# A change to a kernel

A Trainium2 kernel in raw Bass. Each change is traced through the code before it is run; then its result is given, and at the end why.

## The inputs

From the reference program:

~~~python
kernel_name = 'mk_decoder_preln_d1_seqx_r2_3ebc81'
~~~

The reference program's inputs, by name, type and shape:

~~~text
x: float32 [4, 2048, 512]
ctx_1024: float32 [4, 77, 512]
L0_attn_log_dt: float32 [64]
L0_attn_log_Lambda_real: float32 [64]
L0_attn_Lambda_imag: float32 [64]
L0_attn_V: complex64 [64, 64]
L0_attn_Vinv: complex64 [64, 64]
L0_xattn_Wq: float32 [512, 512]
L0_xattn_Wk: float32 [512, 512]
L0_xattn_Wv: float32 [512, 512]
L0_xattn_Wo: float32 [512, 512]
L0_ffn_W_exp: float32 [512, 2048]
L0_ffn_b_exp: float32 [2048]
L0_ffn_up_weights: float32 [11, 1024, 2, 2]
L0_ffn_up_bias: float32 [2048]
L0_ffn_down_weights: float32 [11, 1024, 2, 2]
L0_ffn_W_con: float32 [2048, 512]
L0_ffn_b_con: float32 [512]
L0_ffn_down_bias: float32 [512]
~~~

## The kernel

This version passes the check below. Parts that the changes do not touch are left out, as marked.

~~~python
import concourse.bass as bass
from concourse import mybir
from contextlib import ExitStack
import math
def decoder_layer(nc, x, ctxT, log_dt, log_re, lam_im, vt, vinv, wqT, wkT, wvT, woT, wexpT, bexp, upbias,
                  lo_up, lo_dn, hi_up, hi_dn, wcon, bcon, dbias, ident_in, out):
    F32, F32R, I32 = mybir.dt.float32, mybir.dt.float32r, mybir.dt.int32
    ALU = mybir.AluOpType
    ACT = mybir.ActivationFunctionType
    AX = mybir.AxisListType
    P = 128
    NB, S, D = x.shape
    HS = vt.shape[0]
    L = ctxT.shape[2] // x.shape[0]
    HID = wexpT.shape[0]
    NH = 16
    HD = D // NH
    KC = D // P
    HPC = P // HD
    CK = HPC * L
    KP = (CK + 2) // 3
    CKP = 3 * KP
    NJ = KC * 3
    V_AT = [0, 2 * HD, 5 * HD, 9 * HD]
    MC = HID // P
    LOS = 7
    HIS = 4
    LOW = lo_up.shape[1]
    GT = 512
    FOLD = 16
    T = GT // P
    NG = NB * S // GT
    GB = S // GT
    XW = D + 1
    XP = D + 2
    EPS = 1e-5
    SCALE = 1.0 / math.sqrt(HD)
    MAGIC = 1.5 * 2.0 ** 23
    C1, C2 = 6.28125, 0.001934051513671875
    C3 = 2 * math.pi - C1 - C2
    PI_CLAMP = 3.1415925
    LN2_HI, LN2_LO = 0.693145751953125, 1.428606765330187e-06
    EXP_SERIES = [1.0 / math.factorial(k) for k in range(7, 0, -1)]
    EXP_MAX = 87.0
    x_g = x.rearrange("t (g p) d -> g p t d", p=P)
    x1_d = nc.dram_tensor("x1_scratch", [NB * S, D], F32).ap()
    x2_d = nc.dram_tensor("x2_scratch", [NB * S, D], F32).ap()
    x1_st = x1_d.rearrange("(t g p) d -> g p t d", t=NB, p=P)
    x1_ld = x1_d.rearrange("(g t p) d -> g p t d", t=T, p=P)
    x2_g = x2_d.rearrange("(g t p) d -> g p t d", t=T, p=P)
    out_g = out.rearrange("b s d -> (b s) d").rearrange("(g t p) d -> g p t d", t=T, p=P)
    kt_d = nc.dram_tensor("kt_scratch", [2, P, KC, NB * L], F32).ap()
    v_d = nc.dram_tensor("v_scratch", [2, L, NB, D], F32).ap()
    wu_d = nc.dram_tensor("wu_scratch", [MC, P, D], F32).ap()
    wd_d = nc.dram_tensor("wd_scratch", [MC, P, D], F32).ap()
# ... lines 56 to 59 left out
        def __init__(self, at):
            self.at = at
        def put(self, name, shape, dt):
            size = 4 * math.prod(shape[1:])
            t = nc.alloc_sbuf_tensor_at(name, shape, dt, offset=self.at)
            self.at += -(-size // 32) * 32
            return t
    keep = Region(base)
    ident = keep.put("ident", [P, P], F32)
    up_b = keep.put("up_b", [P, MC], F32)
    st = keep.put("st", [P, T, 6], F32)
    msum = keep.put("msum", [P, T], F32)
# ... lines 72 to 89 left out
    rl = r1.put("rl", [P, NB, P], F32R)
    xu = r1.put("xu", [P, MC, XP], F32)
    yd_at = r1.at
    yd = r1.put("yd", [P, MC, D], F32)
    wgd = r1.put("wgd", [P, LOW], F32)
    wgu_at = r1.at
    wgu = r1.put("wgu", [P, LOW], F32)
    tmp_at = r1.at
    tu = r1.put("tu", [P, 2, 4, XP], F32)
    td = r1.put("td", [P, 2, 3, D], F32)
    hiw = r1.put("hiw", [P, 2, HIS, MC // 2, 4], F32)
    be = r1.put("be", [P, MC], F32)
    ub = r1.put("ub", [P, MC], F32)
    assert r1.at <= nc.sbuf_usable_end
    rs = Region(after_x0)
# ... lines 105 to 121 left out
    rf = Region(wgu_at)
    fold = rf.put("fold", [P, FOLD, D], F32)
    assert rf.at <= tmp_at + 4 * (8 * XP + 6 * D)
    r2 = Region(after_keep)
# ... lines 126 to 135 left out
    ql = r2.put("ql", [P, KC, GT], F32R)
    kh = r2.put("kh", [P, 2, KC, CK], F32R)
    kl = r2.put("kl", [P, 2, KC, CK], F32R)
    assert r2.at <= yd_at
    es = [r2.put(f"es{i}", [P, KC, CKP], F32) for i in range(2)]
# ... lines 141 to 188 left out
    tdn = wgd[:, lo_at[LOS - 1]:lo_at[LOS]]
    with ExitStack() as ctx:
        def sem(name):
            return ctx.enter_context(nc.semaphore(name))
        ps = ctx.enter_context(nc.psum_tensor("ps", [P, 8, 512], F32))
# ... lines 194 to 202 left out
        lo_step, tup_ready, tdn_ready = sem("lo_step"), sem("tup_ready"), sem("tdn_ready")
        xu_pe, bup_pe, bup_back = sem("xu_pe"), sem("bup_pe"), sem("bup_back")
# ... lines 205 to 209 left out
        s5_done, x1_ready = sem("s5_done"), sem("x1_ready")
        up_mul, up_add = sem("up_mul"), sem("up_add")
        dn_q, dn_p, dn_a, dn_b = sem("dn_q"), sem("dn_p"), sem("dn_a"), sem("dn_b")
        fold_pe = sem("fold_pe")
        fold_out = [sem("fold_out_act"), sem("fold_out_dve")]
        fold_stored = [sem(f"fold_stored{i}") for i in range(4)]
        upb_ready = sem("upb_ready")
# ... lines 217 to 219 left out
        k_zero, v_zero, k_loaded, v_loaded = sem("k_zero"), sem("v_zero"), sem("k_loaded"), sem("v_loaded")
# ... lines 221 to 232 left out
        LN_STEPS = 4
        P_SLOT = {2: 0, 3: 4, 0: 14, 1: 21}
        O_SLOT = {2: 3, 3: 7, 0: 18, 1: 20}
        X_SLOT = (9, 11, 17, 19)
        V_SLOT = (8, 10, 12, 13)
        Q_SLOT = 24
        SLOT_GROUP = [-1] * 3 + [-2] + [-1] * 3 + [-2] + [-1, 1, -1, 1, -1, -1] + [0] * 3 + [1, -1, 1, -1] + [0] * 3 + [1] * 4
        SLOTS, HI_SLOTS = 28, 24
        hi_slot = lambda n: n - sum(o < n for o in O_SLOT.values())
        STEPS = MC + KC
        def after(eng, s, n):
            if not (isinstance(n, int) and n == 0):
                eng.wait_ge(s, n)
        class Link:
            def __init__(self, eng, s, n=0):
                self.eng, self.s, self.n = eng, s, n
            def __call__(self, ins, meanwhile=None):
                self.n = self.n + 1
                ins.then_inc(self.s, 1)
                if meanwhile:
                    meanwhile()
                self.eng.wait_ge(self.s, self.n)
        class Slots:
            def __init__(self, s, per):
                self.s, self.per, self.last = s, per, per - 1
            def start(self):
                self.last -= self.per
            def done(self, ins, n):
                ins.then_inc(self.s, n - self.last)
                self.last = n
        def attn_loop(eng, body):
            inside = lambda g: lambda d: 0 <= g + d < NG
            for g in (0, 1):
                body(g, inside(g))
            with eng.Fori(2, NG - 2) as g:
                body(g, lambda d: True)
            for g in range(NG - 2, NG + 2):
                body(g, inside(g))
# ... lines 271 to 278 left out
        assert [(h, c) for h, _, _, c, _ in pieces] == [(0, 0), (1, 0), (1, 1), (2, 1), (2, 2), (3, 2)]
        def split3(pe, bank, parts, first=True, last=True):
            n = 3 * len(parts)
            i = 0
            for ah, al, bh, bl in parts:
                for a, b in ((ah, bh), (ah, bl), (al, bh)):
                    mm = pe.matmul(bank, a, b, start=first and i == 0, stop=last and i == n - 1)
                    i += 1
            return mm
        def pair(m, i, d):
            if m == 0:
                return 4 * i + 2 * d, 4 * i + 2 * d + 1, 2 * i + d
            if m == 1:
                return 4 * i + d, 4 * i + d + 2, 2 * i + d
            if m == 2:
                return i + 8 * d, i + 8 * d + 4, i + 4 * d
            return i + 4 * d, i + 4 * d + 8, i + 4 * d
        def s5_loop(eng, body, between=lambda m: None):
            for m in range(HIS):
                between(m)
                if m == 0:
                    body(0, 0, 0, True, True)
                with eng.Fori(1 if m == 0 else 0, GB if m < HIS - 1 else GB - 2) as i:
                    body(GB * m + i, m, i, True, True)
            body(NG - 2, HIS - 1, GB - 2, True, False)
            body(NG - 1, HIS - 1, GB - 1, False, False)
        def stored(sp, s, g):
            sp.wait_ge(s, (g + 1) * 16)
        block = ctx.enter_context(nc.Block())
        @block.sync
        def _(sp):
# ... lines 310 to 318 left out
            for q in range(4):
                sp.dma_start(xu[:, 4 * q:4 * q + 4, 0:D], wexp_v[:, 4 * q:4 * q + 4, :]).then_inc(xu_loaded[q], 16)
                if q == 0:
                    sp.dma_start(xa[:, 0, :, :], x_g[0]).then_inc(x_loaded, 16)
            sp.dma_start(be[:, :], bexp).then_inc(bias_loaded, 16)
            sp.dma_start(ub[:, :], upbias).then_inc(bias_loaded, 16)
            sp.dma_start(ident[:, :], ident_in).then_inc(ident_loaded, 16)
            sp.dma_start(hiw[:, 0, :, :, :], hi_up).then_inc(hiw_loaded, 16)
            sp.dma_start(hiw[:, 1, :, :, :], hi_dn).then_inc(hiw_loaded, 16)
            yd_v = wcon.rearrange("(c p) n -> p c n", p=P)
            def load_yd(q):
                sp.dma_start(yd[:, 4 * q:4 * q + 4, :], yd_v[:, 4 * q:4 * q + 4, :]).then_inc(yd_loaded, 16)
            def load_x(g):
                sp.wait_ge(x_loaded, 16 * g)
                sp.dma_start(xa[:, g, :, :], x_g[g]).then_inc(x_loaded, 16)
# ... lines 334 to 349 left out
            def s5_store(g):
                sp.wait_ge(x1_ready, KC * g + KC)
                sp.dma_start(x1_st[g], xa[:, g % 4, :, :]).then_inc(x1_stored, 16)
                stored(sp, x1_stored, g)
# ... lines 354 to 361 left out
                    after(sp, x1_loaded, n * 16)
                    sp.dma_start(x1[:, n, :, :], x1_ld[n]).then_inc(x1_loaded, 16)
            sp.dma_start(wq_raw[:, :, :], rows(wqT)).then_inc(wq_loaded, 16)
            def store_fold(half, d):
                for j in range(4):
                    for out in fold_out:
                        sp.wait_ge(out, 8 * half + 2 * j + 2)
                    four = slice(4 * j, 4 * j + 4)
                    sp.dma_start(d[four].rearrange("m p n -> p m n"), fold[:, four, :]).then_inc(fold_stored[j], 16)
            def load_k(b):
                for hl, t in ((0, kh), (1, kl)):
                    for h in range(HPC):
                        sp.dma_start(raw(t[h * HD:(h + 1) * HD, b % 2, :, h * L:(h + 1) * L]),
                                     kt_d[hl, h * HD:(h + 1) * HD, :, b * L:(b + 1) * L]).then_inc(k_loaded, 16)
            def load_v(b):
                for hl, t in ((0, vh), (1, vl)):
                    for h, r, n, c, at in pieces:
                        to = V_AT[c] + h * HD
                        src = v_d[hl, r:r + n, b, :].rearrange("k (f n) -> k f n", f=KC)
                        sp.dma_start(raw(t[at:at + n, :, to:to + HD]),
                                     src[:, :, h * HD:(h + 1) * HD]).then_inc(v_loaded, 16)
            def load_x1(g):
                sp.wait_ge(x1_loaded, g * 16)
                sp.dma_start(x1[:, g % 4, :, :], x1_ld[g]).then_inc(x1_loaded, 16)
            store_fold(0, wu_d)
            load_x1(2)
            sp.wait_ge(k_zero, 1)
            load_k(0)
            store_fold(1, wd_d)
            sp.wait_ge(v_zero, 1)
            load_v(0)
            sp.dma_start(wo_raw[:, :, :], rows(woT)).then_inc(wo_loaded, 16)
            sp.wait_ge(k_loaded, 16 * 2 * HPC)
            load_k(1)
            load_x1(3)
            def store_x2(g):
                sp.wait_ge(dve_slot, SLOTS * g + O_SLOT[3] + 1)
                sp.dma_start(x2_g[g - 2], x1[:, (g + 2) % 4, :, :]).then_inc(x2_stored, 16)
                sp.wait_ge(x2_stored, (g - 1) * 16)
            def turn(g):
                sp.wait_ge(x1_loaded, g * 16 + 32)
                store_x2(g)
                sp.dma_start(x1[:, (g + 2) % 4, :, :], x1_ld[g + 2]).then_inc(x1_loaded, 16)
            for b in range(NB):
                g = GB * b
                if b == 0:
                    turn(2)
                    turn(3)
                    continue
                turn(g)
                if b < NB - 1:
                    sp.wait_ge(s_done, T * g)
                    load_k(b + 1)
                sp.wait_ge(pe_slot, SLOTS * g + V_SLOT[-1] + 1)
                load_v(b)
                if b < NB - 1:
                    with sp.Fori(1, GB) as i:
# ... lines 419 to 423 left out
            def load_w(ms):
                for m in ms:
                    for t, d in ((wu_raw, wu_d), (wd_raw, wd_d)):
                        sp.dma_start(t[m][:, :], d[m]).then_inc(w_loaded[m], 16)
            store_x2(NG - 2)
# ... lines 429 to 444 left out
            def store_out(g):
                sp.wait_ge(out_ready, T * g + T)
                sp.dma_start(out_g[g], x2[:, g % 2, :, :]).then_inc(out_stored, 16)
                stored(sp, out_stored, g)
# ... lines 449 to 453 left out
            store_out(NG - 1)
        @block.gpsimd
        def _(pool):
            nc.gpsimd.memset(rh[:, :, :].bitcast(F32), 0.0)
            nc.gpsimd.memset(rl[:, :, :].bitcast(F32), 0.0).then_inc(r_zero, 1)
            link = Link(pool, lo_step)
            def paths(w, up, loaded, ready, stages=range(1, LOS)):
                pool.wait_ge(loaded, 16)
                for s in stages:
                    n = 2 ** s
# ... lines 464 to 467 left out
                    else:
                        new = new.rearrange("p (h o) -> p h o", o=2)
                        old = old.unsqueeze(2).broadcast_to([P, MC * n, 2])
                    ins = nc.gpsimd.tensor_tensor(new, new, old, ALU.mult)
                    if s < LOS - 1:
                        link(ins)
                    else:
                        ins.then_inc(ready, 1)
            paths(wgu, True, lo_loaded[0], tup_ready)
            nc.gpsimd.memset(mhalf[:, :], -0.5).then_inc(half_ready, 1)
            def rsqrt(n, read, count):
                after(pool, read, count)
                pool.wait_ge(half_ready, 1)
                pool.wait_ge(ln_var, n + 1)
                nc.gpsimd.tensor_tensor(rstd[:, :], var_e[:, :], mhalf[:, :], ALU.pow).then_inc(ln_pow, 1)
                pool.wait_ge(ln_pow, n + 1)
                nc.gpsimd.tensor_tensor(nmr[:, :], nmean[:, :], rstd[:, :], ALU.mult).then_inc(ln_ready, 1)
            rsqrt(0, xn1_ready, 0)
            rsqrt(1, xn1_ready, T)
            pool.wait_ge(yd_loaded, 16 * 4)
            def body(g, m, i, more, ahead):
                md = HIS - 1 - m
                after(pool, dn_b, 2 * g)
                after(pool, dn_a, 2 * g)
                pool.wait_ge(hiw_loaded, 32)
                for d in range(2):
                    ca, cb, q = pair(md, i, d)
                    nc.gpsimd.tensor_tensor(td[:, d, 1, :], yd[:, cb, :],
                                            hiw[:, 1, md, q, 2:3].broadcast_to([P, D]), ALU.mult).then_inc(dn_p, 1)
                pool.wait_ge(dn_p, 2 * g + 2)
                pool.wait_ge(dn_q, 2 * g + 2)
                if ahead:
                    rsqrt(g + 2, xn1_ready, T * (g + 2))
                for d in range(2):
                    ca, cb, q = pair(md, i, d)
                    nc.gpsimd.tensor_tensor(yd[:, ca, :], td[:, d, 0, :], td[:, d, 1, :], ALU.add).then_inc(dn_a, 1)
                for d in range(2 if more else 1):
                    ca, cb, q = pair(m, i, d)
                    for o, c in ((0, ca), (1, cb)):
                        pool.wait_ge(up_mul, 8 * g + 4 * d + 4)
                        pool.wait_ge(bup_back, 1)
                        nc.gpsimd.tensor_tensor(xu[:, c, 0:XW], tu[:, d, 2 * o, 0:XW], tu[:, d, 2 * o + 1, 0:XW],
                                                ALU.add).then_inc(up_add, 1)
            def down_paths(m):
                if m:
                    stages = {1: range(1, LOS - 2), 2: [LOS - 2], 3: [LOS - 1]}[m]
                    paths(wgd, False, lo_loaded[1], tdn_ready, stages)
            s5_loop(pool, body, down_paths)
            rsqrt(NG, xn1_ready, T * NG)
            pool.wait_ge(fold_pe, MC)
            pool.wait_ge(upb_ready, 1)
            nc.gpsimd.memset(kh[:, :, :, :].bitcast(F32), 0.0)
            nc.gpsimd.memset(kl[:, :, :, :].bitcast(F32), 0.0).then_inc(k_zero, 1)
            pool.wait_ge(fold_pe, 2 * MC)
            nc.gpsimd.memset(vh[:, :, :].bitcast(F32), 0.0)
            nc.gpsimd.memset(vl[:, :, :].bitcast(F32), 0.0)
            for e in es:
                z = nc.gpsimd.memset(e[:, :, CK:CKP], 0.0)
            z.then_inc(v_zero, 1)
            pool.wait_ge(v_zero, 1)
            def norm(g, has):
                if not has(0):
                    return
                if has(1):
                    rsqrt(NG + 1 + g, xn2_ready, g + 1)
                for t in range(T):
                    pool.wait_ge(rinv_ready, T * g + t + 1)
                    e = es[t % 2][:, :, 0:CK].rearrange("p f (h k) -> p f h k", k=L)
                    r = rinv[:, t % 2, :].rearrange("p (f h) -> p f h", f=KC)
                    for f in range(KC):
                        mul = nc.gpsimd.tensor_tensor(e[:, f], e[:, f], r[:, f].unsqueeze(2).broadcast_to([P, HPC, L]), ALU.mult)
                    mul.then_inc(p_ready, 1)
            attn_loop(pool, norm)
            rsqrt(2 * NG, xn2_ready, NG)
            pool.wait_ge(ob_loaded, 32)
            nc.gpsimd.tensor_tensor(ob[:, :], ob[:, :], ob2[:, :], ALU.add).then_inc(ob_ready, 1)
            pool.wait_ge(ob_ready, 1)
            def bias(g, more):
                pool.wait_ge(xn3_ready, g + 1)
                for t in range(T):
                    add = nc.gpsimd.tensor_tensor(x2[:, g % 2, t, :], x2[:, g % 2, t, :], ob[:, :], ALU.add)
                add.then_inc(x2b_ready, 1)
                if more:
                    rsqrt(2 * NG + 1 + g, xn3_ready, g + 1)
            with pool.Fori(0, NG - 1) as g:
                bias(g, True)
            bias(NG - 1, False)
        @block.scalar
        def _(act):
            A = nc.scalar.activation
# ... lines 558 to 561 left out
            def apply_tile(xs, xn, t):
                return A(xn[:, t, :], xs[:, t, :], ACT.Identity, bias=nmr[:, t:t + 1], scale=rstd[:, t:t + 1])
            def apply(xs, xn, ready):
                for t in range(T):
                    ins = apply_tile(xs, xn, t)
                ins.then_inc(ready, 1)
            def apply1(g):
                act.wait_ge(ln_ready, g + 1)
                after(act, t1_done, KC * g)
                for t in range(T):
                    apply_tile(xa[:, g % 4], xn1, t).then_inc(xn1_ready, 1)
            def hi1_piece(g, c):
                act.wait_ge(t1_done, KC * g + c + 1)
                A(xt1h[:, g % 2, c, :], ps[:, c, :], ACT.Copy).then_inc(hi1_done, 1)
            def hi1(g):
                for c in range(KC):
                    hi1_piece(g, c)
# ... lines 579 to 594 left out
            for c in range(0, MC, 2):
                act.wait_ge(xu_pe, c + 1)
                A(xu[:, c, 0:D], ps[:, 4 + c % 4, :], ACT.Copy).then_inc(xu_back[0], 1)
                n = c // 2 - (MC // 2 - 1 - KC)
                if 0 <= n < KC:
                    hi1_piece(0, n)
            apply1(1)
            act.wait_ge(v_stored, 32)
            act.wait_ge(hiw_loaded, 32)
            act.wait_ge(xu_back[1], MC // 2)
            act.wait_ge(bup_back, 1)
            def body(g, m, i, more, ahead):
                if more:
                    after(act, s5_done, KC * g)
                    hi1(g + 1)
                for d in range(2):
                    after(act, up_add, 4 * g)
                    ca, cb, q = pair(m, i, d)
                    for o in range(2):
                        A(tu[:, d, 2 * o, 0:XW], xu[:, ca, 0:XW], ACT.Copy, scale=hiw[:, 0, m, q, 2 * o:2 * o + 1]).then_inc(up_mul, 1)
                        A(tu[:, d, 2 * o + 1, 0:XW], xu[:, cb, 0:XW], ACT.Copy, scale=hiw[:, 0, m, q, 2 * o + 1:2 * o + 2]).then_inc(up_mul, 1)
                if ahead:
                    apply1(g + 2)
            s5_loop(act, body)
            act.wait_ge(up_add, 4 * NG)
            act.wait_ge(dn_a, 2 * NG)
            act.wait_ge(dn_b, 2 * NG)
            def fold_piece(n):
                act.wait_ge(fold_pe, n + 1)
                if n >= FOLD:
                    act.wait_ge(fold_stored[n % FOLD // 4], 16)
                A(fold[:, n % FOLD, :], ps[:, n % 8, :], ACT.Copy).then_inc(fold_out[0], 1)
            def apply2(g):
                act.wait_ge(ln_ready, NG + g + 1)
                apply(x1[:, g % 4], xn2, xn2_ready)
            for n in range(0, MC, 2):
                fold_piece(n)
                if n == 6:
                    apply2(0)
            for c in range(KC):
                act.wait_ge(pre_pe, c + 1)
                A(xt2h[:, c, :], ps[:, 4 + c, :], ACT.Copy).then_inc(pre_hi, 1)
            act.wait_ge(wq_loaded, 16)
            A(wqh[:, :, :], wq_raw[:, :, :], ACT.Copy).then_inc(wq_hi, 1)
            for n in range(MC, 2 * MC, 2):
                fold_piece(n)
            for c in range(KC):
                act.wait_ge(pre_pe, KC + c + 1)
                A(qh[:, c, :], ps[:, 4 + c, :], ACT.Copy).then_inc(pre_hi, 1)
            for j in range(4):
                act.wait_ge(fold_stored[j], 16 * 2)
            def apply3(g):
                act.wait_ge(ln_ready, 2 * NG + g + 1)
                apply(x2[:, g % 2], xn3, xn3_ready)
            def split_w(m):
                act.wait_ge(w_loaded[m], 32)
                A(wuh[m][:, :], wu_raw[m][:, :], ACT.Copy).then_inc(w_hi, 1)
                A(wdh[m][:, :], wd_raw[m][:, :], ACT.Copy).then_inc(w_hi, 1)
            his = Slots(act_hi, HI_SLOTS)
            def attn_act(g, has):
                his.start()
                if isinstance(g, int) and g == NG + 1:
                    for c in range(KC):
# ... lines 658 to 661 left out
                def hi(out, n):
                    act.wait_ge(pe_slot, SLOTS * g + n + 1)
                    bank = ps[:, 4 + n % 4, :]
                    if len(out.shape) == 3:
                        bank = bank[0:KP].rearrange("p (j n) -> p j n", j=4)
                    his.done(A(out, bank, ACT.Copy), hi_slot(n))
                def hi_p(t, d):
                    if has(d):
                        for q in range(3):
                            hi(pth[:, 4 * q:4 * q + 4, t * P:(t + 1) * P], P_SLOT[t] + q)
                def hi_x(c):
                    if has(1):
                        hi(xt2h[:, c, :], X_SLOT[c])
                def hi_v(f):
                    if has(-1):
                        hi(aoh[:, f, :], V_SLOT[f])
                def hi_q(o):
                    if has(1):
                        hi(qh[:, o, :], Q_SLOT + o)
                def exp(t):
                    if has(0):
                        act.wait_ge(e_ready, T * g + t + 1)
                        e = es[t % 2][:, :, 0:CK]
                        A(e, e, ACT.Exp, scale=SCALE).then_inc(exp_done, 1)
# ... lines 686 to 688 left out
                if has(1):
                    apply2(g + 1)
                hi_v(0)
                hi_x(0)
# ... lines 693 to 714 left out
            def up_hi(g, k, n_gelu, m):
                bank = ps[:, 4 + (k + 2) % 4, :]
                act.wait_ge(pe_step, STEPS * g + k + 3)
                A(bank, bank, ACT.Gelu, bias=up_b[:, m:m + 1]).then_inc(act_gelu, 1)
                act.wait_ge(act_gelu, MC * g + n_gelu + 3)
                A(gth[:, m % 4, :], bank, ACT.Copy).then_inc(act_step, 1)
# ... lines 721 to 739 left out
            with act.Fori(1, NG - 1) as g:
                ffn_act(g, False)
            ffn_act(NG - 1, True)
        @block.vector
        def _(dve):
            V = nc.vector
            col = lambda k: sm[:, k:k + 1]
            link = Link(dve, ln_step)
            def exp(k, w, to):
                x, n, r, p, two = (sm[:, j:j + w] for j in (k, 20, 22, 24, 26))
                link(V.tensor_scalar(x, x, EXP_MAX, -EXP_MAX, ALU.min, ALU.max))
                link(V.tensor_scalar(n, x, 1.0 / math.log(2.0), MAGIC, ALU.mult, ALU.add))
                link(V.tensor_scalar(n, n, MAGIC, None, ALU.subtract))
                V.tensor_scalar(two.bitcast(I32), n, 127.0, 2.0 ** 23, ALU.add, ALU.mult)
                link(V.scalar_tensor_tensor(r, n, -LN2_HI, x, ALU.mult, ALU.add))
                link(V.scalar_tensor_tensor(r, n, -LN2_LO, r, ALU.mult, ALU.add))
                link(V.tensor_scalar(p, r, EXP_SERIES[0], None, ALU.mult))
                for c in EXP_SERIES[1:]:
                    link(V.scalar_tensor_tensor(p, p, c, r, ALU.add, ALU.mult))
                link(V.scalar_tensor_tensor(sm[:, to:to + w], p, 1.0, two, ALU.add, ALU.mult))
            dve.wait_ge(s5_loaded, 80)
            exp(0, 2, 3)
            link(V.tensor_scalar(col(7), col(2), col(3), None, ALU.mult))
            link(V.tensor_scalar(col(8), col(7), 1.0 / (2 * math.pi), MAGIC, ALU.mult, ALU.add))
            link(V.tensor_scalar(col(8), col(8), MAGIC, None, ALU.subtract))
            link(V.scalar_tensor_tensor(col(9), col(8), -C1, col(7), ALU.mult, ALU.add))
# ... lines 766 to 777 left out
            link(V.tensor_tensor(col(15), col(14), col(14), ALU.mult))
            link(V.tensor_scalar(col(15), col(15), -2.0, 1.0, ALU.mult, ALU.add))
            V.tensor_tensor(col(16), col(6), col(15), ALU.mult)
            link(V.tensor_tensor(col(17), col(6), col(13), ALU.mult))
            link(V.tensor_scalar(col(18), col(17), -1.0, None, ALU.mult))
            V.tensor_scalar(t0[:, :], vi[:, :], col(18), None, ALU.mult)
            link(V.tensor_scalar(t1[:, :], vr[:, :], col(17), None, ALU.mult))
            V.scalar_tensor_tensor(avr[:, :], vr[:, :], col(16), t0[:, :], ALU.mult, ALU.add)
            link(V.scalar_tensor_tensor(avi[:, :], vi[:, :], col(16), t1[:, :], ALU.mult, ALU.add))
            V.tensor_scalar(avn[:, :], avi[:, :], -1.0, None, ALU.mult).then_inc(s5_dve, 1)
            setup_steps = link.n
            def spread(xs, tiles):
                for t in tiles:
                    ins = V.bn_stats(st[:, t, :], xs[:, t, :])
                return ins
            def moments(n, others=(None,) * 4):
                link = Link(dve, ln_step, setup_steps + LN_STEPS * n + 1)
                if others[0]:
                    others[0]()
                dve.wait_ge(ln_step, setup_steps + LN_STEPS * n + 1)
                after(dve, ln_ready, n)
                V.tensor_tensor(msum[:, :], st[:, :, 1], st[:, :, 4], ALU.add)
                V.tensor_tensor(nsq[:, :], st[:, :, 1], st[:, :, 4], ALU.subtract)
                link(V.tensor_tensor(sq[:, :], st[:, :, 2], st[:, :, 5], ALU.add), others[1])
                V.tensor_scalar(nmean[:, :], msum[:, :], -0.5, None, ALU.mult)
                link(V.tensor_tensor(nsq[:, :], nsq[:, :], nsq[:, :], ALU.mult), others[2])
                link(V.scalar_tensor_tensor(sq[:, :], nsq[:, :], D / 4, sq[:, :], ALU.mult, ALU.add), others[3])
                V.tensor_scalar(var_e[:, :], sq[:, :], 1.0 / D, EPS, ALU.mult, ALU.add).then_inc(ln_var, 1)
            def stats(n, xs, *others):
                spread(xs, range(T)).then_inc(ln_step, 1)
                moments(n, *others)
            def stats1(g, *others):
                dve.wait_ge(x_loaded, 16 * g + 16)
                stats(g, xa[:, g % 4], *others)
# ... lines 812 to 831 left out
            def lo1_piece(g, c):
                dve.wait_ge(hi1_done, KC * g + c + 1)
                sub(xt1l[:, g % 2, c, :], ps[:, c, :], xt1h[:, g % 2, c, :]).then_inc(lo1_done, 1)
            def lo1(g):
                for c in range(KC):
                    lo1_piece(g, c)
            for c in range(1, MC, 2):
                dve.wait_ge(xu_pe, c + 1)
                V.tensor_copy(xu[:, c, 0:D], ps[:, 4 + c % 4, :]).then_inc(xu_back[1], 1)
                n = c // 2
                if n == 2:
# ... lines 843 to 851 left out
            dve.wait_ge(bup_pe, 1)
            V.tensor_copy(xu[:, :, D], ps[:, 4, 0:MC]).then_inc(bup_back, 1)
            dve.wait_ge(hiw_loaded, 32)
            dve.wait_ge(yd_loaded, 16 * 4)
            def body(g, m, i, more, ahead):
                md = HIS - 1 - m
                def product(d, r):
                    ca, cb, q = pair(md, i, d)
                    mul = V.tensor_scalar(td[:, d, 2 * r, :], yd[:, ca, :], hiw[:, 1, md, q, r:r + 1], None, ALU.mult)
                    if r == 1:
                        mul.then_inc(dn_q, 1)
                products = [lambda d=d, r=r: product(d, r) for d in range(2) for r in range(2)]
                after(dve, dn_a, 2 * g)
                after(dve, dn_b, 2 * g)
                if ahead:
                    stats1(g + 2, products)
                else:
                    for p in products:
                        p()
                for d in range(2):
                    ca, cb, q = pair(md, i, d)
                    dve.wait_ge(dn_p, 2 * g + d + 1)
                    dve.wait_ge(dn_q, 2 * g + d + 1)
                    V.scalar_tensor_tensor(yd[:, cb, :], yd[:, cb, :], hiw[:, 1, md, q, 3:4], td[:, d, 2, :],
                                           ALU.mult, ALU.add).then_inc(dn_b, 1)
                if more:
                    lo1(g + 1)
                for c in range(KC):
                    dve.wait_ge(s5_done, KC * g + c + 1)
                    xs = xa[:, g % 4, :, c * P:(c + 1) * P]
                    V.tensor_tensor(xs, xs, ps[:, 4 + c, :].rearrange("p (t n) -> p t n", t=T), ALU.add).then_inc(x1_ready, 1)
            s5_loop(dve, body)
            ca, cb, q = pair(HIS - 1, GB - 1, 1)
            dve.wait_ge(up_mul, 8 * NG)
            dve.wait_ge(bup_back, 1)
            for o, c in ((0, ca), (1, cb)):
                V.tensor_tensor(xu[:, c, 0:XW], tu[:, 1, 2 * o, 0:XW], tu[:, 1, 2 * o + 1, 0:XW], ALU.add).then_inc(up_add, 1)
            def spread2(g, tiles):
                if tiles[0] == 0:
                    dve.wait_ge(x1_loaded, 16 * g + 16)
                ins = spread(x1[:, g % 4], tiles)
                if tiles[-1] == T - 1:
                    ins.then_inc(ln_step, 1)
            def moments2(g):
                moments(NG + g)
            spread2(0, range(T))
            moments2(0)
            dve.wait_ge(up_add, 4 * NG)
            V.tensor_tensor(up_b[:, :], xu[:, :, D], ub[:, :], ALU.add).then_inc(upb_ready, 1)
            dve.wait_ge(dn_a, 2 * NG)
            def fold_piece(n):
                dve.wait_ge(fold_pe, n + 1)
                if n >= FOLD:
                    dve.wait_ge(fold_stored[n % FOLD // 4], 16)
                V.tensor_copy(fold[:, n % FOLD, :], ps[:, n % 8, :]).then_inc(fold_out[1], 1)
            for n in range(1, MC, 2):
                fold_piece(n)
            for c in range(KC):
                dve.wait_ge(pre_hi, c + 1)
                sub(xt2l[:, c, :], ps[:, 4 + c, :], xt2h[:, c, :]).then_inc(pre_lo, 1)
            dve.wait_ge(wq_hi, 1)
            sub(wql[:, :, :], wq_raw[:, :, :], wqh[:, :, :]).then_inc(wq_lo, 1)
            for n in range(MC + 1, 2 * MC, 2):
                fold_piece(n)
            spread2(1, range(T))
            for c in range(KC):
                dve.wait_ge(pre_hi, KC + c + 1)
                sub(ql[:, c, :], ps[:, 4 + c, :], qh[:, c, :]).then_inc(pre_lo, 1)
            for j in range(4):
                dve.wait_ge(fold_stored[j], 16 * 2)
            def stats3(g):
                dve.wait_ge(x2_loaded, 16 * g + 16)
                stats(2 * NG + g, x2[:, g % 2])
            def split_w(m):
                for i, (hi, lo, whole) in enumerate(((wuh, wul, wu_raw), (wdh, wdl, wd_raw))):
                    dve.wait_ge(w_hi, 2 * m + i + 1)
                    sub(lo[m][:, :], whole[m][:, :], hi[m][:, :]).then_inc(w_lo, 1)
            los = Slots(dve_slot, SLOTS)
            def attn_dve(g, has):
                los.start()
                def lo(out, hi, n):
                    dve.wait_ge(act_hi, HI_SLOTS * g + hi_slot(n) + 1)
                    bank = ps[:, 4 + n % 4, :]
                    if len(out.shape) == 3:
                        bank = bank[0:KP].rearrange("p (j n) -> p j n", j=4)
                    los.done(sub(out, bank, hi), n)
                def lo_p(t, d):
                    if has(d):
                        for q in range(3):
                            part = lambda w: w[:, 4 * q:4 * q + 4, t * P:(t + 1) * P]
                            lo(part(ptl), part(pth), P_SLOT[t] + q)
                def lo_x(c):
                    if has(1):
                        lo(xt2l[:, c, :], xt2h[:, c, :], X_SLOT[c])
                def lo_v(f):
                    if has(-1):
                        lo(aol[:, f, :], aoh[:, f, :], V_SLOT[f])
                def lo_q(o):
                    if has(1):
                        lo(ql[:, o, :], qh[:, o, :], Q_SLOT + o)
                def residual(t, d):
                    if has(d):
                        dve.wait_ge(pe_slot, SLOTS * g + O_SLOT[t] + 1)
                        xs = x1[:, (g + d + 4) % 4, t, :]
                        los.done(V.tensor_tensor(xs, xs, ps[:, 4 + O_SLOT[t] % 4, :], ALU.add), O_SLOT[t])
                def shift(t):
                    if not has(0):
                        return
                    n = T * g + t
                    sc = ps[:, 0:KC, 0:CK].rearrange("p f (h k) -> p f h k", k=L)
                    mx = rmax[:, t % 2, :].rearrange("p (f h) -> p f h", f=KC)
                    dve.wait_ge(s_done, n + 1)
                    V.tensor_reduce(mx, sc, AX.X, ALU.max).then_inc(max_step, 1)
                    dve.wait_ge(max_step, n + 1)
                    V.tensor_tensor(es[t % 2][:, :, 0:CK].rearrange("p f (h k) -> p f h k", k=L), sc,
                                    mx.unsqueeze(3).broadcast_to([P, KC, HPC, L]), ALU.subtract).then_inc(e_ready, 1)
                def sums(t):
                    if not has(0):
                        return
                    n = T * g + t
                    dve.wait_ge(exp_done, n + 1)
                    V.tensor_reduce(rsum[:, t % 2, :].rearrange("p (f h) -> p f h", f=KC),
                                    es[t % 2][:, :, 0:CK].rearrange("p f (h k) -> p f h k", k=L), AX.X, ALU.add).then_inc(sum_step, 1)
                    dve.wait_ge(sum_step, n + 1)
                    V.reciprocal(rinv[:, t % 2, :], rsum[:, t % 2, :]).then_inc(rinv_ready, 1)
# ... lines 977 to 1026 left out
            def up_lo(g, k, m):
                dve.wait_ge(act_step, STEPS * g + k + 3)
                sub(gtl[:, m % 4, :], ps[:, 4 + (k + 2) % 4, :], gth[:, m % 4, :]).then_inc(dve_step, 1)
            up_lo(0, -2, 0)
            up_lo(0, -1, 1)
            def ffn_dve(g, last):
# ... lines 1033 to 1049 left out
                for t in range(T):
                    dve.wait_ge(acc_done, T * g + t + 1)
                    xs = x2[:, g % 2, t, :]
                    V.tensor_tensor(xs, xs, ps[:, t, :], ALU.add).then_inc(out_ready, 1)
            ffn_dve(0, False)
            with dve.Fori(1, NG - 1) as g:
                ffn_dve(g, False)
            ffn_dve(NG - 1, True)
        @block.tensor
        def _(pe):
            def two(bank, a, b, c, d):
                pe.matmul(bank, a, b, start=True, stop=False)
                return pe.matmul(bank, c, d, start=False, stop=True)
            pe.wait_ge(kctx_loaded, 32)
            for f in range(KC):
                for k in range(KC):
                    mm = pe.matmul(ps[:, 4 + f, 0:NB * L], wk[:, k, f * P:(f + 1) * P], cT[:, k, :], start=(k == 0), stop=(k == KC - 1))
                mm.then_inc(kv_pe, 1)
            flat = lambda w: w[:, :, :].rearrange("q a p -> q (a p)")
            pe.wait_ge(s5_dve, 2)
            U = (flat(ur2), flat(ui2), flat(un2))
            pe.wait_ge(wv_loaded, 16)
            for k in range(NB):
                if k == 0:
                    two(ps[:, 0, 0:HS], U[0], vr[:, :], U[2], vi[:, :])
                    two(ps[0:HS, 0, 128:256], vr[:, :], U[0], vi[:, :], U[2])
                    mm = two(ps[0:HS, 0, 256:384], vr[:, :], U[1], vi[:, :], U[0])
                else:
                    pe.wait_ge(s5_dve, 3 + k)
                    wr, wi = wr2[k - 1][:, :], wi2[k - 1][:, :]
                    mm = two(ps[:, k, 0:HS], wr, avr[:, :], wi, avn[:, :])
                    if k < NB - 1:
                        two(ps[0:HS, k, 128:256], avr[:, :], wr, avn[:, :], wi)
                        mm = two(ps[0:HS, k, 256:384], avr[:, :], wi, avi[:, :], wr)
                mm.then_inc(s5_pe, 1)
                pe.wait_ge(kv_lo, k + 1)
                for c in range(KC):
                    mm = pe.matmul(ps[0:L, 4 + k, :], cT[:, c, k * L:(k + 1) * L], wv[:, c, :], start=(c == 0), stop=(c == KC - 1))
                mm.then_inc(kv_pe, 1)
            def t1(g):
                for t in range(T):
                    pe.wait_ge(xn1_ready, T * g + t + 1)
                    for c in range(KC):
                        if t == 0 and (not isinstance(g, int) or g):
                            pe.wait_ge(lo1_done, KC * g + c - 3)
                        mm = pe.transpose(ps[:, c, t * P:(t + 1) * P], xn1[:, t, c * P:(c + 1) * P], ident[:, :])
                        if t == T - 1:
                            mm.then_inc(t1_done, 1)
            pe.wait_ge(tup_ready, 1)
            for c in range(MC):
# ... lines 1100 to 1105 left out
                if c == 4:
                    pe.wait_ge(ident_loaded, 16)
                    pe.wait_ge(r_lo, NB)
                    t1(0)
                pe.matmul(ps[:, 4 + c % 4, :], tup[:, c * P:(c + 1) * P], xu[:, c, 0:D], start=True, stop=True).then_inc(xu_pe, 1)
            pe.wait_ge(bias_loaded, 32)
            pe.wait_ge(xu_back[0], (MC - 4) // 2 + 1)
            for c in range(MC):
                mm = pe.matmul(ps[:, 4, c:c + 1], tup[:, c * P:(c + 1) * P], be[:, c:c + 1], start=True, stop=True)
            mm.then_inc(bup_pe, 1)
            pe.wait_ge(bup_back, 1)
            for half in xu_back:
                pe.wait_ge(half, MC // 2)
            def body(g, s, more):
                if more:
                    t1(g + 1)
                after(pe, x1_ready, KC * g)
                for c in range(KC):
                    pe.wait_ge(lo1_done, KC * g + c + 1)
                    for j in range(NB):
                        sl = slice(j * P, (j + 1) * P)
                        r_h = rh[:, 0:NB - j, :].rearrange("p k n -> p (k n)")
                        r_l = rl[:, 0:NB - j, :].rearrange("p k n -> p (k n)")
                        mm = split3(pe, ps[:, 4 + c, j * P:NB * P], [(xt1h[:, s, c, sl], xt1l[:, s, c, sl], r_h, r_l)],
                                    first=(j == 0), last=(j == NB - 1))
                    mm.then_inc(s5_done, 1)
            body(0, 0, True)
            body(1, 1, True)
            with pe.Fori(1, NG // 2 - 1) as h:
                body(2 * h, 0, True)
                body(2 * h + 1, 1, True)
            body(NG - 2, 0, True)
            body(NG - 1, 1, False)
            pe.wait_ge(up_add, 4 * NG)
            pe.wait_ge(x1_ready, KC * NG)
            def turn2(bank, c):
                for t in range(T):
                    mm = pe.transpose(bank[:, t * P:(t + 1) * P], xn2[:, t, c * P:(c + 1) * P], ident[:, :])
                return mm
            def query(bank, o):
                cols = slice(o * P, (o + 1) * P)
                return split3(pe, bank, [(wqh[:, k, cols], wql[:, k, cols], xt2h[:, k, :], xt2l[:, k, :]) for k in range(KC)])
            def fold_bank(n):
                if n >= 8:
                    pe.wait_ge(fold_out[n % 2], (n - 8) // 2 + 1)
                return ps[:, n % 8, :]
            for n in range(MC):
                bank = fold_bank(n)
                for k in range(KC):
                    mm = pe.transpose(bank[:, k * P:(k + 1) * P], xu[:, n, k * P:(k + 1) * P], ident[:, :])
                mm.then_inc(fold_pe, 1)
            for out in fold_out:
                pe.wait_ge(out, MC // 2)
            pe.wait_ge(xn2_ready, 1)
            for k in range(KC):
                turn2(ps[:, 4 + k, :], k).then_inc(pre_pe, 1)
            pe.wait_ge(dn_a, 2 * NG)
            pe.wait_ge(dn_b, 2 * NG)
            pe.wait_ge(tdn_ready, 1)
            for n in range(MC, 2 * MC):
                c = n - MC
                if c == 4:
                    pe.wait_ge(pre_lo, KC)
                pe.matmul(fold_bank(n), tdn[:, c * P:(c + 1) * P], yd[:, c, :], start=True, stop=True).then_inc(fold_pe, 1)
            for out in fold_out:
                pe.wait_ge(out, MC)
            pe.wait_ge(wq_lo, 1)
            for o in range(KC):
                query(ps[:, 4 + o, :], o).then_inc(pre_pe, 1)
            def turn3(bank, c):
                for t in range(T):
                    mm = pe.transpose(bank[:, t * P:(t + 1) * P], xn3[:, t, c * P:(c + 1) * P], ident[:, :])
                return mm
            slots = Slots(pe_slot, SLOTS)
            def attn_pe(g, has):
                slots.start()
                def bank(n):
                    last = SLOTS * g + n - 4
                    if isinstance(g, int):
                        while last >= 0 and not 0 <= last // SLOTS + SLOT_GROUP[last % SLOTS] < NG:
                            last -= 4
                        last = max(last, -1)
                    after(pe, dve_slot, last + 1)
                    return ps[:, 4 + n % 4, :]
                def scores(t):
                    if not has(0):
                        return
                    if t == 0:
# ... lines 1194 to 1201 left out
                    for f in range(KC):
                        mm = split3(pe, ps[:, f, 0:CK], [(qh[:, f, tok], ql[:, f, tok], kh[:, b, f, :], kl[:, b, f, :])])
                    mm.then_inc(s_done, 1)
                def turn_p(t, d):
                    if not has(d):
                        return
                    pe.wait_ge(p_ready, T * g + T * d + t + 1)
                    for q in range(3):
                        b = bank(P_SLOT[t] + q)
                        for j in range(4):
                            f, c = divmod(4 * q + j, 3)
                            mm = pe.transpose(b[0:KP, j * P:(j + 1) * P], es[t % 2][:, f, c * KP:(c + 1) * KP], ident[:, :])
                        slots.done(mm, P_SLOT[t] + q)
                def turn_x(c):
                    if not has(1):
                        return
                    if c == 0:
                        pe.wait_ge(xn2_ready, g + 2)
                    slots.done(turn2(bank(X_SLOT[c]), c), X_SLOT[c])
                def values(f):
# ... lines 1222 to 1229 left out
                    for i, (c, v, pt) in enumerate(passes):
                        mm = pe.matmul(b[0:(c + 2) * HD], v[:, f, V_AT[c]:V_AT[c + 1]], pt[:, 3 * f + c, :],
                                       start=(i == 0), stop=(i == len(passes) - 1))
                    slots.done(mm, V_SLOT[f])
                def project(t, d):
                    if not has(d):
                        return
                    if t == 0:
                        pe.wait_ge(dve_slot, SLOTS * g + V_SLOT[-1] + 1)
                        pe.wait_ge(wo_lo, 1)
                    tok = slice(t * P, (t + 1) * P)
                    slots.done(split3(pe, bank(O_SLOT[t]), [(aoh[:, f, tok], aol[:, f, tok], woh[:, f, :], wol[:, f, :])
                                                            for f in range(KC)]), O_SLOT[t])
# ... lines 1243 to 1272 left out
            def up(bank, m, s, first):
                if first:
                    pe.wait_ge(w_lo, 2 * m + 1)
                return split3(pe, bank, [(wuh[m][:, k * P:(k + 1) * P], wul[m][:, k * P:(k + 1) * P], xt3h[:, s, k, :], xt3l[:, s, k, :])
                                         for k in range(KC)])
            pe.wait_ge(pre3_lo, KC)
            pe.wait_ge(dve_slot, SLOTS * NG + O_SLOT[1] + 1)
            for m in range(2):
                up(ps[:, 4 + m, :], m, 0, True).then_inc(pe_step, 1)
            pe.wait_ge(dve_slot, SLOTS * (NG + 1) + O_SLOT[3] + 1)
            def ffn_pe(g, last):
                k = 0
                first = isinstance(g, int) and g == 0
                def bank():
                    pe.wait_ge(dve_step, STEPS * g + max(k - 1, 1))
                    return ps[:, 4 + (k + 2) % 4, :]
                for m in range(MC):
# ... lines 1290 to 1305 left out
                    for t in range(T):
# ... lines 1307 to 1309 left out
                        if m == MC - 1:
                            mm.then_inc(acc_done, 1)
            ffn_pe(0, False)
            with pe.Fori(1, NG - 1) as g:
# ... lines 1314 to 1332 left out
def kernel(**inputs):
# ... lines 1334 to 1370 left out
    for name, a in arrays.items():
        feed[f"in_{name}"] = a
        aps.append(nc.dram_tensor(f"in_{name}", a.shape, mybir.dt.from_np(a.dtype), kind="ExternalInput").ap())
    out = nc.dram_tensor("out_x", arrays["x"].shape, mybir.dt.float32, kind="ExternalOutput").ap()
# ... lines 1375 to 1378 left out
~~~

## The check

Each version is built for the chip and then run in the instruction-level simulator with its race detector on. The run must end, and the outputs must be finite and agree with the reference within bounds. A version can fail by a data race, a semaphore race, a deadlock, NaN or inf, wrong values, a read of memory that it has not written, or a refusal by the build. The simulator fills memory that was never written with NaN and refuses most reads of bytes that still belong to an earlier tile. The race detector takes semaphore waits and drains, with what follows from them, as order. Queue order serves between TensorE's matmuls and transposes, except in the row-tile case below; on another engine it does not order a compute instruction's write after an earlier compute instruction's read, whatever the distance. It also counts as data races, when nothing orders them, two engines on one PSUM bank and 32-partition quadrant, reads included; two matmuls from different row tiles of one tiling mode into one bank and quadrant; and two Pool instructions in which different Q7 cores both read or both write the same 16 partitions, the cores being counted from each operand's start partition. A wait on an engine's compute instruction covers its earlier compute instructions. Most reads of SBUF or PSUM bytes last written under another tensor's name are refused, padding included.

## Change 1, to the kernel above

~~~diff
--- before.py
+++ after.py
@@ -28,6 +28,7 @@
     LOW = lo_up.shape[1]
     GT = 512
     FOLD = 16
+    IN_WGU = LOW // D
     T = GT // P
     NG = NB * S // GT
     GB = S // GT
@@ -383,14 +384,15 @@
             def load_x1(g):
                 sp.wait_ge(x1_loaded, g * 16)
                 sp.dma_start(x1[:, g % 4, :, :], x1_ld[g]).then_inc(x1_loaded, 16)
-            store_fold(0, wu_d)
+            store_fold(0, wd_d)
             load_x1(2)
-            sp.wait_ge(k_zero, 1)
-            load_k(0)
-            store_fold(1, wd_d)
             sp.wait_ge(v_zero, 1)
             load_v(0)
             sp.dma_start(wo_raw[:, :, :], rows(woT)).then_inc(wo_loaded, 16)
+            store_fold(1, wu_d)
+            sp.wait_ge(k_zero, 1)
+            load_k(0)
+            sp.wait_ge(k_zero, 2)
             sp.wait_ge(k_loaded, 16 * 2 * HPC)
             load_k(1)
             load_x1(3)
@@ -515,15 +517,16 @@
             s5_loop(pool, body, down_paths)
             rsqrt(NG, xn1_ready, T * NG)
             pool.wait_ge(fold_pe, MC)
-            pool.wait_ge(upb_ready, 1)
-            nc.gpsimd.memset(kh[:, :, :, :].bitcast(F32), 0.0)
-            nc.gpsimd.memset(kl[:, :, :, :].bitcast(F32), 0.0).then_inc(k_zero, 1)
-            pool.wait_ge(fold_pe, 2 * MC)
             nc.gpsimd.memset(vh[:, :, :].bitcast(F32), 0.0)
             nc.gpsimd.memset(vl[:, :, :].bitcast(F32), 0.0)
             for e in es:
                 z = nc.gpsimd.memset(e[:, :, CK:CKP], 0.0)
             z.then_inc(v_zero, 1)
+            pool.wait_ge(fold_pe, 2 * MC)
+            pool.wait_ge(upb_ready, 1)
+            for b in range(2):
+                nc.gpsimd.memset(kh[:, b].bitcast(F32), 0.0)
+                nc.gpsimd.memset(kl[:, b].bitcast(F32), 0.0).then_inc(k_zero, 1)
             pool.wait_ge(v_zero, 1)
             def norm(g, has):
                 if not has(0):
@@ -616,9 +619,6 @@
                 if ahead:
                     apply1(g + 2)
             s5_loop(act, body)
-            act.wait_ge(up_add, 4 * NG)
-            act.wait_ge(dn_a, 2 * NG)
-            act.wait_ge(dn_b, 2 * NG)
             def fold_piece(n):
                 act.wait_ge(fold_pe, n + 1)
                 if n >= FOLD:
@@ -628,9 +628,12 @@
                 act.wait_ge(ln_ready, NG + g + 1)
                 apply(x1[:, g % 4], xn2, xn2_ready)
             for n in range(0, MC, 2):
+                if IN_WGU <= n < IN_WGU + 2:
+                    act.wait_ge(up_add, 4 * NG)
+                    act.wait_ge(dn_a, 2 * NG)
+                    act.wait_ge(dn_b, 2 * NG)
+                    apply2(0)
                 fold_piece(n)
-                if n == 6:
-                    apply2(0)
             for c in range(KC):
                 act.wait_ge(pre_pe, c + 1)
                 A(xt2h[:, c, :], ps[:, 4 + c, :], ACT.Copy).then_inc(pre_hi, 1)
@@ -896,15 +899,16 @@
                 moments(NG + g)
             spread2(0, range(T))
             moments2(0)
-            dve.wait_ge(up_add, 4 * NG)
-            V.tensor_tensor(up_b[:, :], xu[:, :, D], ub[:, :], ALU.add).then_inc(upb_ready, 1)
-            dve.wait_ge(dn_a, 2 * NG)
             def fold_piece(n):
                 dve.wait_ge(fold_pe, n + 1)
                 if n >= FOLD:
                     dve.wait_ge(fold_stored[n % FOLD // 4], 16)
                 V.tensor_copy(fold[:, n % FOLD, :], ps[:, n % 8, :]).then_inc(fold_out[1], 1)
             for n in range(1, MC, 2):
+                if IN_WGU <= n < IN_WGU + 2:
+                    dve.wait_ge(up_add, 4 * NG)
+                    dve.wait_ge(dn_a, 2 * NG)
+                    V.tensor_tensor(up_b[:, :], xu[:, :, D], ub[:, :], ALU.add).then_inc(upb_ready, 1)
                 fold_piece(n)
             for c in range(KC):
                 dve.wait_ge(pre_hi, c + 1)
@@ -1136,8 +1140,6 @@
                 body(2 * h + 1, 1, True)
             body(NG - 2, 0, True)
             body(NG - 1, 1, False)
-            pe.wait_ge(up_add, 4 * NG)
-            pe.wait_ge(x1_ready, KC * NG)
             def turn2(bank, c):
                 for t in range(T):
                     mm = pe.transpose(bank[:, t * P:(t + 1) * P], xn2[:, t, c * P:(c + 1) * P], ident[:, :])
@@ -1149,24 +1151,27 @@
                 if n >= 8:
                     pe.wait_ge(fold_out[n % 2], (n - 8) // 2 + 1)
                 return ps[:, n % 8, :]
+            pe.wait_ge(dn_a, 2 * NG)
+            pe.wait_ge(dn_b, 2 * NG)
+            pe.wait_ge(tdn_ready, 1)
             for n in range(MC):
-                bank = fold_bank(n)
-                for k in range(KC):
-                    mm = pe.transpose(bank[:, k * P:(k + 1) * P], xu[:, n, k * P:(k + 1) * P], ident[:, :])
-                mm.then_inc(fold_pe, 1)
+                if n == 4:
+                    pe.wait_ge(x1_ready, KC * NG)
+                pe.matmul(fold_bank(n), tdn[:, n * P:(n + 1) * P], yd[:, n, :], start=True, stop=True).then_inc(fold_pe, 1)
             for out in fold_out:
                 pe.wait_ge(out, MC // 2)
             pe.wait_ge(xn2_ready, 1)
             for k in range(KC):
                 turn2(ps[:, 4 + k, :], k).then_inc(pre_pe, 1)
-            pe.wait_ge(dn_a, 2 * NG)
-            pe.wait_ge(dn_b, 2 * NG)
-            pe.wait_ge(tdn_ready, 1)
+            pe.wait_ge(up_add, 4 * NG)
             for n in range(MC, 2 * MC):
                 c = n - MC
                 if c == 4:
                     pe.wait_ge(pre_lo, KC)
-                pe.matmul(fold_bank(n), tdn[:, c * P:(c + 1) * P], yd[:, c, :], start=True, stop=True).then_inc(fold_pe, 1)
+                bank = fold_bank(n)
+                for k in range(KC):
+                    mm = pe.transpose(bank[:, k * P:(k + 1) * P], xu[:, c, k * P:(k + 1) * P], ident[:, :])
+                mm.then_inc(fold_pe, 1)
             for out in fold_out:
                 pe.wait_ge(out, MC)
             pe.wait_ge(wq_lo, 1)
~~~

### Trace

1. The hunks, in order.
- New constant `IN_WGU = LOW // D`.
- sync: `store_fold(0, ...)` now goes to `wd_d` and half 1 to `wu_d`; `load_v(0)` and the `wo_raw` load move ahead of `load_k(0)`; an extra `k_zero >= 2` wait is added.
- gpsimd: `vh`, `vl` and the `es` pads are zeroed after `fold_pe >= MC`. `kh`/`kl` are zeroed after `fold_pe >= 2*MC` and `upb_ready`, one `b` at a time, with two `k_zero` increments.
- scalar: the `up_add`/`dn_a`/`dn_b` waits move into the fold loop, in front of `apply2(0)`.
- vector: the `up_add`/`dn_a` waits and the `up_b` sum move into the fold loop.
- tensor: the `tdn`×`yd` matmuls become pieces 0..MC-1 and the `xu` transposes pieces MC..2MC-1. `x1_ready` is waited for at n == 4, `up_add` before the second half.

2. Sizes. Four `q` loads of four chunks give MC = 16. KC = 4 gives D = 512, and XP = 514. With `pair` reaching q = 7, GB = 4 and NG = 16. The last path stage is `tdn`, MC*P = 2048 columns. If the stages double from 32, LOW = 32+64+...+2048 = 4064 and IN_WGU = 7. The first `lo_at` lines are left out, but the code uses LOW itself.

3. Which early fold slots lie wholly in `wgu`? `fold` starts at `wgu_at`, and slot n covers words 512n..512n+511. Slots 0..6 end at 3584, below 4064; slot 7 (3584..4095) enters `tu`. ACT takes even n: `IN_WGU <= n < IN_WGU + 2` fires at n = 8. DVE takes odd n: it fires at n = 7. For any LOW the window of two holds exactly one even and one odd number, and earlier n on each engine end by (LOW//D)*D. The guard is exact.

4. May slots 0..6 overwrite `wgu` before `up_add` is complete? The readers of `wgu` are Pool's `paths` and PE's `tup` matmuls. PE waits for `tup_ready`, and those matmuls precede every fold matmul. Each writer has `wait_ge(fold_pe, n + 1)`, which covers earlier PE work. No reader remains.

5. Slots from 7 up touch `tu`, 8*514 = 4112 words at 4064..8175; slot 15 ends at 8192, so it takes 16 words of `td[:, 0, 0]`. ACT waits for `up_add >= 64`, `dn_a >= 32` and `dn_b >= 32` before slot 8. DVE waits for `up_add` and `dn_a` before slot 7. Reads of `tu` end with `up_add`, by Pool and by DVE's last two sums. `td[:, 0, 0]` is read only by the Pool add that raises `dn_a`. DVE's own product there is ordered through `dn_q`, Pool, `dn_a`. Order holds.

6. PSUM for the first half. n = 0..3 write banks 0..3, last read by `hi1(15)` and `lo1(15)`. PE's `body(NG - 1, 1, False)` waited for `lo1_done >= 64`, and DVE raises that after `hi1_done`, so both readers are done. n = 4..7 write banks 4..7, read by DVE's residual sums; `pe.wait_ge(x1_ready, KC * NG)` comes at n == 4. n = 8..15 wait for `fold_out[n % 2]` from 1 to 4. Banks are clear of collision at every trip.

7. PE operands: `yd` is final through `dn_a`, `dn_b`; `tdn` through `tdn_ready`, whose last stage Pool runs before m = 3. In the second half `xu` is final through `up_add >= 64`. n = 16..19 reuse banks 0..3 behind `fold_out`; at c == 4 `pre_lo >= KC` frees banks 4..7 from `turn2`. Shapes and dtypes are those of the old instructions.

8. Could the new waits close a cycle? ACT at n = 8 runs `apply2(0)`, needing `ln_ready >= 17`; Pool's `rsqrt(NG)` comes before its `fold_pe` wait and needs DVE's `moments2(0)`, before any fold. PE through n = 15 needs only four pieces from each engine: ACT's n = 0, 2, 4, 6 and DVE's 1, 3, 5, 7. DVE's n = 7 needs `up_add`, from Pool's loop and DVE's own earlier sums. `xn2_ready` then lets PE run `turn2`. SP's `store_fold(0)` needs eight pieces each; then `v_zero` needs `fold_pe` 16; `store_fold(1)` needs half two, which waits on `fold_stored` 16 from the half already issued; `k_zero` needs `fold_pe` 32 and `upb_ready` from n = 7. Everything advances.

9. Semaphores. `k_zero` goes 1, 2 on one engine; `load_k(0)` waits for 1, after both b = 0 memsets, and `load_k(1)` for 2. `fold_stored[j]` can only reach 16 from half 0, since half 1's store waits for fold pieces that wait for that 16. No wait is met by the wrong increment.

10. Who loses protection from the swap? `kh`, `kl` and `ql` lie in `r2` below `yd_at` and can cover `xu`. The memsets now follow `fold_pe >= 32` and `upb_ready` (DVE's read of `xu[:, :, D]`). `ql` and `qh` are written after `pre_pe > KC`, behind all transposes. Their PE wait `fold_out >= 16` on DVE also covers the `up_b` read.

11. The `es` pads, `vh` and `vl` are now written while `xu` is live. `es[0]` starts at `r2.at <= yd_at`, so its head may lie under the tail of `xu`. Does the pad write reach there? `e[:, :, CK:CKP]` first touches byte 4*CK of `es[0]`; if L is about 77, that is 1232. The gap `yd_at - r2.at` depends on lines left out (72-89, 126-135). A plausible layout puts 76 KiB before `xu` in `r1` and 80 KiB before `ql` in `r2`, leaving a gap near 0.9 KB, under 1232; this is not proved. `yd` itself and `wgd` are consumed at `fold_pe >= 16`, so an overlay there is safe. Whole `es` writes come only in attention.

12. `xt2h`, `xt2l`, `wqh` and `wql` are now written before `xu` is transposed. Whether one of them lies over `xu` is in the left-out lines; with `qh` directly before `ql`, only `qh` would. `xn2` still follows ACT's `fold_pe >= 7`, which implies `x1_ready` 64, as before. The placement of `wo_raw`, loaded after `v_zero`, is also unprinted.

13. `wd_d` and `wu_d` receive matching halves: matmul pieces to `wd_d`, transposes to `wu_d`. ACT and DVE still wait for `fold_stored >= 32` on all four, so later weight loads keep their order. `load_x1(3)` now follows `k_zero >= 2`, hence the whole fold.

14. Weighing: every printed path closes. The riskiest new access is the early zeroing of `es` pads, `vh` and `vl` beside a live `xu`; `pool.wait_ge(fold_pe, MC)` closes it for `yd`, while its distance from `xu` rests on unprinted sizes. Should it fail, a data race would come first. The forecast is a pass.

Verdict before the run: it passes the check (chance of passing: 77 in 100).

### Result

The version passed the check.

## Why change 1 passed

A near version failed with a data race:

~~~text
RaceCondition: Single-core race (core 0)
WRITE(fold_104) without proper synchronization with prior op READ(tu_73) which is Pool instruction #177, but this WRITE is only synchronized with Pool instructions through #176.
Prior Instruction I-1286 :  PL TensorTensor wait:S[bup_back]>=1 out=[dt.float32@xu_69_set+1542:[[8224, 128], [1, 513]]] in=[dt.float32@tu_73_set:[[4112, 128], [1, 513]], dt.float32@tu_73_set+514:[[4112, 128], [1, 513]]] op=AluOpType.add  update:S[up_add]++1
Current Instruction I-4597 : DVE TensorCopy wait:S[fold_pe]>=8 out=[dt.float32@fold_104_set+3584:[[8192, 128], [1, 512]]] in=[dt.float32@ps_set+3584:[[4096, 128], [1, 512]]]  update:S[fold_out_dve]++1
~~~

From that version to this one:

~~~diff
--- before.py
+++ after.py
@@ -29,4 +29,5 @@
     GT = 512
     FOLD = 16
+    IN_WGU = LOW // D
     T = GT // P
     NG = NB * S // GT
@@ -628,5 +629,5 @@
                 apply(x1[:, g % 4], xn2, xn2_ready)
             for n in range(0, MC, 2):
-                if n == FOLD // 2:
+                if IN_WGU <= n < IN_WGU + 2:
                     act.wait_ge(up_add, 4 * NG)
                     act.wait_ge(dn_a, 2 * NG)
@@ -905,5 +906,5 @@
                 V.tensor_copy(fold[:, n % FOLD, :], ps[:, n % 8, :]).then_inc(fold_out[1], 1)
             for n in range(1, MC, 2):
-                if n == FOLD // 2 + 1:
+                if IN_WGU <= n < IN_WGU + 2:
                     dve.wait_ge(up_add, 4 * NG)
                     dve.wait_ge(dn_a, 2 * NG)
~~~

The tightest place is the DVE's fold piece 7. `fold` starts at `wgu_at`, so slots 0 to 6 cover 3584 words. Slot 7 covers words 3584 to 4095 and runs past `wgu` into `tu`.

The guard `if IN_WGU <= n < IN_WGU + 2:` holds one even and one odd index. Every earlier piece on either engine ends by `IN_WGU * D <= LOW`. With `IN_WGU` at 7, the DVE waits for `up_add` before slot 7 and ACT before slot 8.

The near version tested `n == FOLD // 2 + 1` on the DVE, which is 9, so slot 7 went unguarded. Its message shows that write: `fold_104_set+3584` behind `fold_pe` >= 8, against a Pool read of `tu_73_set`. The Pool output at 1542 = 3 × 514 in `xu`, from `tu`'s d = 0 half, is likely `body(NG - 1, ...)`, chunk 3.

`fold_pe` no longer implied `up_add`: PE waits for `dn_a` before the first matmul and for `up_add` only before the transposes. That fits order through Pool #176, likely the last `dn_a` add, and none for #177, the next `up_add` add. In the kernel before the change PE's and the DVE's own early `up_add` waits covered it. The rule comes from the message: a write needs a wait covering another engine's earlier read.

On a chip. No chip run of this version is shown, and a pass in the simulator leaves that open.

The trace in hindsight. Steps 3 and 5 decided it: they place slot 7 across the end of `wgu` and find the DVE's `up_add` wait in front of it, which is the pair in the near version's message. 

Step 2's LOW = 4064 rested on a guess about left-out `lo_at` lines; the message shows only that slot 7 reaches `tu`, and step 3's argument holds for any LOW. Step 5's 16-word overlap into `td` depends on that guess.

Step 11's L, KiB figures and gap, and step 12's placements, rested on left-out lines. The pass settles that no racing overlap with `xu` exists there for the checker. Step 14 ranked that unprinted layout as riskiest; the near version broke at slot 7 instead.

To carry over. When a wait moves into a loop that fills a buffer laid over several older ones, compute the first index on each engine whose slot crosses into a buffer still being read, and check that the guard fires by that index for even and odd alike.
